# A change to a kernel

A Trainium2 kernel in raw Bass. Each change is traced through the code before it is run; then its result is given, and at the end why.

## The inputs

The reference program's inputs, by name, type and shape:

~~~text
x: float32 [3125, 256]
src: int32 [100000]
dst: int32 [100000]
edge_attr_128: float32 [100000, 128]
edge_weight: float32 [100000]
edge_weight_n2: float32 [100000]
L0_gnn_W1: float32 [256, 256]
L0_gnn_W2: float32 [256, 256]
L1_gnn_Wn: float32 [256, 256]
L1_gnn_bn: float32 [256]
L1_gnn_We: float32 [256, 128]
L1_gnn_be: float32 [256]
L1_gnn_attn: float32 [1, 1, 256]
L2_gnn_gamma: float32 [256]
L2_gnn_beta: float32 [256]
L2_gnn_W_in: float32 [256, 256]
L2_gnn_b_in: float32 [256]
L2_gnn_W_out: float32 [256, 256]
L2_gnn_b_out: float32 [256]
L2_gnn_W_x2i: float32 [512, 512]
L2_gnn_b_x2i: float32 [512]
L2_gnn_W_h2h: float32 [256, 512]
L3_gnn_W_conv: float32 [256, 128]
L3_gnn_b_conv: float32 [128]
L3_gnn_W_lin: float32 [128, 64]
L3_gnn_b_lin: float32 [64]
L3_gnn_W_dec1: float32 [64, 128]
L3_gnn_b_dec1: float32 [128]
L3_gnn_W_dec2: float32 [128, 256]
L3_gnn_b_dec2: float32 [256]
~~~

## The kernel

This version passes the check below. Parts that the changes do not touch are left out, as marked.

~~~python
import concourse.bass as bass
from concourse import mybir
from contextlib import ExitStack
fp32 = mybir.dt.float32
bf16 = mybir.dt.bfloat16
i32 = mybir.dt.int32
ALU = mybir.AluOpType
ACT = mybir.ActivationFunctionType
AX = mybir.AxisListType
ds = bass.ds
N = 3125
E = 100000
D = 256
DE = 128
P = 125
NB = N // P
EC = E // P
L = 128
BUCKETS = NB * NB
G = 8
RING = 4
PARTS = 4
W = G // PARTS
NC = (E + BUCKETS * (L - 1)) // L + (G - 1) * NB
NC = -(-NC // G) * G
NG = NC // G
NT = -(-NG // RING)
NGA = (NT + 1) * RING
NCA = NGA * G
F = 8
SRC, DST, WIN, WOUT, EDGE = range(5)
TS = 128
# ... lines 33 to 35 left out
class Steps:
    def __init__(self, sems, unroll, amount=1, i0=0):
        self.sems, self.unroll, self.amount, self.i0 = sems, unroll, amount, i0
    def from_turn(self, i0):
        return Steps(self.sems, self.unroll, self.amount, i0)
    def sem(self, j):
        return self.sems[j % len(self.sems)]
# ... lines 43 to 45 left out
    def after(self, eng, i, j):
        eng.wait_ge(self.sem(j), (self._count(i, j) + 1) * self.amount)
    def freed(self, eng, i, j):
        eng.wait_ge(self.sem(j), self._count(i, j) * self.amount)
class Chain:
    def __init__(self, eng, sem, start=0):
        self.eng, self.sem, self.start, self.n = eng, sem, start, 0
    def __call__(self, ins):
        self.n += 1
        ins.then_inc(self.sem, 1)
        self.eng.wait_ge(self.sem, self.start + self.n)
class Scope:
    def __init__(self, nc, ctx, tag):
        self.nc, self.ctx, self.tag = nc, ctx, tag
        self.sems = []
        self.regs = {}
    def sb(self, name, shape, dt=fp32):
        return self.ctx.enter_context(self.nc.sbuf_tensor(f"{self.tag}_{name}", shape, dt))
    def ps(self, name, shape, dt=fp32):
        return self.ctx.enter_context(self.nc.psum_tensor(f"{self.tag}_{name}", shape, dt))
    def sem(self, name):
        self.sems.append(self.ctx.enter_context(self.nc.semaphore(f"{self.tag}_{name}")))
        return self.sems[-1]
    def registers(self, eng, name):
        if (eng, name) not in self.regs:
            self.regs[eng, name] = [self.ctx.enter_context(eng.register(f"{self.tag}_{name}{n}")) for n in range(G)]
        return self.regs[eng, name]
# ... lines 73 to 80 left out
def phase_order(nc, k, src, dst, w_in, w_out, edge_attr, we, be, attn):
    ctx = ExitStack()
    with ctx:
# ... lines 84 to 98 left out
        with ExitStack() as inner:
# ... lines 100 to 118 left out
            row = a.sb("row", [1, NCA])
            rq = a.sb("rq", [1, NCA])
            pT = a.ps("pT", [128, 16, 128])
            pM = a.ps("pM", [128, 512])
            pK = a.ps("pK", [128, 512])
            pR = a.ps("pR", [128, 1024])
            loaded, consts, filled = a.sem("loaded"), a.sem("consts"), a.sem("filled")
            dve_chain, keyed, hot, turned = a.sem("dve_chain"), a.sem("keyed"), a.sem("hot"), a.sem("turned")
            copied, stored, counted, summed, m4ed = (a.sem(n) for n in ("copied", "stored", "counted", "summed", "m4ed"))
# ... lines 128 to 130 left out
            with nc.Block() as block:
# ... lines 132 to 152 left out
                def _(pool):
# ... lines 154 to 165 left out
                    nc.gpsimd.memset(k["ident"][:, :], 0.0).then_inc(pool_chain, 1)
# ... lines 167 to 169 left out
                    made(nc.gpsimd.affine_select(out=k["ident"][:, :], in_=k["ident"][:, :], compare_op=ALU.not_equal,
# ... lines 171 to 176 left out
                def _(dve):
# ... lines 178 to 184 left out
                    for raw, blk, f in ((raws, sblk, SRC), (rawd, dblk, DST)):
# ... lines 186 to 191 left out
                    for blk, oh in ((sblk, ohs), (dblk, ohd)):
                        v.tensor_tensor(oh[:, :, :], blk[:, :].unsqueeze(2).to_broadcast([P, EC, NB]),
                                        io25[:, :].unsqueeze(1).to_broadcast([P, EC, NB]), ALU.is_equal).then_inc(hot, 1)
                    dve.wait_ge(counted, 1)
                    v.tensor_copy(m4[:, :], pM[0:4 * NB, 0:4 * NB]).then_inc(m4ed, 1)
                    dve.wait_ge(summed, 1)
                    chain(v.tensor_copy(tot[:, :], pK[0:NB, 0:NB]))
                    chain(v.tensor_scalar(nch[:, :], tot[:, :], (L - 1) / 2.0, 1.0 / L, ALU.add, ALU.mult))
# ... lines 200 to 202 left out
                    chain(v.tensor_scalar(grp[:, :], inc[:, NB - 1:NB], (G - 1) / 2.0, 1.0 / G, ALU.add, ALU.mult))
# ... lines 204 to 208 left out
                    chain(v.tensor_scalar(turns[:, :], pK[0:1, 128 + NB:129 + NB], (RING - 1) / 2.0, 1.0 / RING, ALU.add, ALU.mult))
# ... lines 210 to 213 left out
                    chain(v.scalar_tensor_tensor(first[:, :], g0[:, :].to_broadcast([NB, NB]), float(G), first[:, :], ALU.mult, ALU.add))
                    chain(v.tensor_scalar(base[:, :], first[:, :], float(L), None, ALU.mult))
# ... lines 216 to 221 left out
                    for h in range(4):
                        w = NCA // 4
                        dve.wait_ge(rowed, h + 1)
                        chain(v.tensor_copy(row[:, h * w:(h + 1) * w], pR[0:1, (h % 2) * 512:(h % 2) * 512 + w]))
                        dve.sem_inc(packed, 1)
                    chain(v.tensor_scalar(row[:, :], row[:, :], -1.0, None, ALU.add))
                    chain(v.tensor_scalar(rq[:, :], row[:, :], -float(NB // 2), 1.0 / NB, ALU.add, ALU.mult))
                    chain(v.tensor_scalar(rq[:, :], rq[:, :], MAGIC, None, ALU.add))
                    chain(v.tensor_scalar(rq[:, :], rq[:, :], -MAGIC, None, ALU.add))
                    chain(v.scalar_tensor_tensor(row[:, :], rq[:, :], -float(NB), row[:, :], ALU.mult, ALU.add))
                    chain(v.tensor_scalar(k["tile_at"][:, :], row[:, :], float(TS), None, ALU.mult))
                    chain(v.tensor_scalar(k["parts_at"][SRC][:, :], row[:, :], 3.0, None, ALU.mult))
                    chain(v.tensor_scalar(k["parts_at"][DST][:, :], rq[:, :], 3.0, None, ALU.mult))
                @block.scalar
                def _(act):
# ... lines 237 to 239 left out
                    for t in range(2):
                        act.wait_ge(turned, t + 1)
                        nc.scalar.copy(keyt[:, t, :, :], pT[0:100, 8 * t:8 * t + 8, 0:P]).then_inc(copied, 1)
                @block.tensor
                def _(pe):
                    t_ = nc.tensor
                    pe.wait_ge(spread, 1)
                    for t in range(2):
                        t_.matmul(pK[0:P, 384:512], attnb[:, t, :], we_sb[:, t, :], start=(t == 0), stop=(t == 1))
                    for t in range(2):
                        ins = t_.matmul(pM[0:P, 256:257], attnb[:, t, :], bec[:, t:t + 1], start=(t == 0), stop=(t == 1))
                    ins.then_inc(vdone, 1)
                    pe.wait_ge(keyed, 1)
                    for t, what in enumerate((key, dblk)):
                        for q in range(8):
                            ins = t_.transpose(pT[0:100, 8 * t + q, 0:P], what[:, 100 * q:100 * q + 100], k["ident"][0:P, 0:P])
                        ins.then_inc(turned, 1)
                    pe.wait_ge(hot, 2)
                    t_.matmul(pM[0:4 * NB, 0:4 * NB], k["zeros_bf"][0:P, 0:4 * NB], k["zeros_bf"][0:P, 0:4 * NB],
                              start=True, stop=False, skip_group_check=True)
                    with pe.Fori(0, EC // 8) as i:
                        for j in range(2):
                            c = 8 * i + 4 * j
                            t_.matmul(pM[0:4 * NB, 0:4 * NB], ohd[:, ds(c, 4), :].rearrange("p a b -> p (a b)"),
                                      ohs[:, ds(c, 4), :].rearrange("p a b -> p (a b)"),
                                      start=False, stop=False, skip_group_check=True)
                    t_.matmul(pM[0:4 * NB, 0:4 * NB], k["zeros_bf"][0:P, 0:4 * NB], k["zeros_bf"][0:P, 0:4 * NB],
                              start=False, stop=True, skip_group_check=True).then_inc(counted, 1)
                    pe.wait_ge(m4ed, 1)
                    for j in range(4):
                        ins = t_.matmul(pK[0:NB, 0:NB], k["ident"][0:4 * NB, NB * j:NB * j + NB],
                                        m4[:, NB * j:NB * j + NB], start=(j == 0), stop=(j == 3))
                    ins.then_inc(summed, 1)
                    pe.wait_ge(grouped, 1)
                    t_.matmul(pK[0:1, 128:128 + NB + 1], grp[:, :], ptri[:, 0:NB + 1], start=True, stop=True)
                    t_.matmul(pK[0:NB, 256:257], ptri[:, 0:NB], grp[:, :], start=True, stop=True).then_inc(prefixed, 1)
                    pe.wait_ge(listed, 1)
                    for h in range(4):
# ... lines 278 to 280 left out
                        t_.matmul(pR[0:1, (h % 2) * 512:(h % 2) * 512 + w], k["ones"][0:NB, 0:1],
                                  acc[:, h * w:(h + 1) * w], start=True, stop=True).then_inc(rowed, 1)
            clear_semaphores(nc, a)
        with ExitStack() as inner:
# ... lines 285 to 301 left out
            pK = b.ps("pK", [128, 512])
            pL = b.ps("pL", [128, 2, 512])
            loaded = b.steps("loaded", 2, 2, 16)
            hot = b.steps("hot", 2, 2)
# ... lines 306 to 311 left out
            dve_chain, passed = b.sem("dve_chain"), b.sem("passed")
            slots = k["slots"].rearrange("l c f -> (l c) f")
            PER = 13
            with nc.Block() as block:
                @block.sync
                def _(sp):
# ... lines 318 to 320 left out
                    with sp.Fori(0, EC // C // 2) as i:
                        for h in range(2):
                            ranked.freed(sp, i, h)
                            hot.freed(sp, i, h)
# ... lines 325 to 329 left out
                def _(dve):
# ... lines 331 to 334 left out
                    with dve.Fori(0, EC // C // 2) as i:
                        for h in range(2):
# ... lines 337 to 345 left out
                            dve.sem_inc(hot.sem(h), 1)
# ... lines 347 to 351 left out
                            chain(v.tensor_reduce(col[:, h, :], prod[:, h, :, :], AX.X, ALU.add))
# ... lines 353 to 358 left out
                            chain(v.tensor_reduce(pos[:, h, :], hit[:, h, :, :], AX.X, ALU.add))
                            chain(v.tensor_tensor(pos[:, h, :], pos[:, h, :], rank[:, h, :], ALU.add))
                            chain(v.tensor_scalar(chk[:, h, :], pos[:, h, :], -(L - 1) / 2.0, 1.0 / L, ALU.add, ALU.mult))
                            chain(v.tensor_scalar(chk[:, h, :], chk[:, h, :], MAGIC, None, ALU.add))
                            chain(v.tensor_scalar(chk[:, h, :], chk[:, h, :], -MAGIC, None, ALU.add))
                            chain(v.scalar_tensor_tensor(pos[:, h, :], chk[:, h, :], -float(L), pos[:, h, :], ALU.mult, ALU.add))
# ... lines 365 to 380 left out
                def _(pe):
                    t_ = nc.tensor
                    t_.matmul(pK[0:NB, 0:NB], k["ident"][0:NB, 0:NB], base[:, :], start=True, stop=False,
                              skip_group_check=True).then_inc(counted, 1)
                    with pe.Fori(0, EC // C // 2) as i:
                        for h in range(2):
                            g = 2 * i + h
                            hot.after(pe, i, h)
                            placed.freed(pe, i, h)
                            for j in range(C):
                                pe.wait_ge(copied, g * C + j + 1)
                                t_.matmul(pK[0:NB, 0:NB], ohd[:, h, j, :], ohs[:, h, j, :], start=False, stop=False,
                                          skip_group_check=True).then_inc(counted, 1)
                                ins = t_.matmul(pL[0:P, h, NB * j:NB * j + NB], ohdT[:, h, j * P:(j + 1) * P], pre[:, h, j, :],
# ... lines 395 to 397 left out
                def _(pool):
                    with pool.Fori(0, EC // C // 2) as i:
                        for h in range(2):
                            placed.after(pool, i, h)
                            staged.after(pool, i, h)
                            pool.sem_inc(passed, 1)
# ... lines 404 to 410 left out
class Norm:
    CHAINED = 5
    def __init__(self, s):
        self.stats, self.mv = s.sb("stats", [P, 2, 6]), s.sb("mv", [P, 2, 2])
        self.ve, self.sd, self.rs = s.sb("ve", [P, 2]), s.sb("sd", [P, 2]), s.sb("rs", [P, 2])
        self.shifted = s.steps("shifted")
        self.rooted = s.steps("rooted")
        self.passed = s.sem("passed")
    def on_dve(self, nc, dve, chain, i, j, r, y):
        h, v = j % 2, nc.vector
        chain(v.bn_stats(self.stats[:, h, :], r))
        dve.sem_inc(self.passed, 1)
        chain(v.bn_aggr(self.mv[:, h, :], self.stats[:, h, :]))
        chain(v.tensor_scalar(self.ve[:, h:h + 1], self.mv[:, h, 1:2], EPS, None, ALU.add))
        dve.sem_inc(self.shifted.sem(j), 1)
        self.rooted.after(dve, i, j)
        chain(v.reciprocal(self.rs[:, h:h + 1], self.sd[:, h:h + 1]))
        chain(v.tensor_scalar(y, r, self.mv[:, h, 0:1], self.rs[:, h:h + 1], ALU.subtract, ALU.mult))
    def on_act(self, nc, act, i, j):
        h = j % 2
        self.shifted.after(act, i, j)
        nc.scalar.activation(self.sd[:, h:h + 1], self.ve[:, h:h + 1], ACT.Sqrt).then_inc(self.rooted.sem(j), 1)
def load_rows(sp, rows, sem):
    for tile, vector in rows:
        sp.dma_start(tile[:, :], vector.partition_broadcast(P)).then_inc(sem, 16)
def group_range(eng, k, d):
    g0 = eng.value_load(k["group_start"][0:1, ds(d, 1)], min_val=0, max_val=NG - 1)
    g1 = eng.value_load(k["group_start"][0:1, ds(d + 1, 1)], min_val=1, max_val=NG)
    return g0, g1
def tiles_of(ps):
    return ps[0:P, 0:NB * TS].rearrange("p (s q) -> p s q", q=TS)
def word(k, c, f):
# ... lines 443 to 453 stand in the diff
                         skip_group_check=True)
class Ring:
    def __init__(self, s, parts):
        self.parts = parts
        self.buf = s.sb("ring", [L, RING, len(parts), G * P], bf16)
        self.landed = [s.sem(f"landed{r}") for r in range(RING)]
        self.arrived, self.passed = s.sem("arrived"), s.sem("ring_passed")
    def on_sp(self, sp, k, read):
        hot = k["hot"]
        def load(g, j):
            for n, part in enumerate(self.parts):
                sp.dma_start(self.buf[:, j % RING, n, :], hot[ds(g, 1), :, part, :].rearrange("o p n -> (o p) n")
                             ).then_inc(self.landed[j % RING], 16)
        n = 16 * len(self.parts)
        for j in range(RING - 1):
            load(j, j)
        with sp.Fori(0, turns_of(sp, k)) as i:
            for j in range(RING):
                g = RING * i + j
                for sem in read:
                    sp.wait_ge(sem, g)
                load(g + RING - 1, j + RING - 1)
                sp.wait_ge(self.landed[j], n * i + n)
                sp.sem_inc(self.arrived, 1)
        turns = turns_of(sp, k)
        for j in range(RING - 1):
            sp.wait_ge(self.landed[j], n * turns + n)
        sp.sem_inc(self.passed, 1)
    def part(self, g, n, c0=0, c1=G):
        return self.slot(g % RING, n, c0, c1)
    def slot(self, r, n, c0, c1):
        return self.buf[:, ds(r, 1), n, c0 * P:c1 * P].rearrange("p a n -> p (a n)")
def phase_adjacency(nc, k):
    ctx = ExitStack()
    with ctx:
        s = Scope(nc, ctx, "adj")
# ... lines 490 to 499 stand in the diff
            @block.sync
            def _(sp):
                sp.dma_start(k["edges"][:, :, :], k["slots"]).then_inc(loaded, 16)
                turns = turns_of(sp, k)
                with sp.Fori(0, turns + 1) as i:
                    for j in range(RING):
                        g = RING * i + j
                        sp.wait_ge(hot, g + 1)
                        sp.dma_start(k["hot"][ds(g, 1)].rearrange("o p t n -> (o p) (t n)"),
                                     ring[:, j, :, :].rearrange("p t n -> p (t n)")).then_inc(saved[j], 16)
                turns = turns_of(sp, k)
                for j in range(RING):
                    sp.wait_ge(saved[j], 16 * turns + 16)
# ... lines 513 to 519 stand in the diff
                        g = RING * i + j
                        dve.wait_ge(used, g + 1)
                        dve.wait_ge(saved[j], 16 * i)
                        for c in range(G):
                            for f in (SRC, DST):
                                ins = nc.vector.tensor_scalar(ring[:, j, f, c * P:(c + 1) * P], k["iota_bf"][:, :],
# ... lines 526 to 531 stand in the diff
                dve.wait_ge(ended, 1)
            @block.scalar
            def _(act):
                with act.Fori(0, NB // 5) as i:
                    for j in range(5):
                        d = 5 * i + j
                        g1 = act.value_load(k["group_start"][0:1, ds(d + 1, 1)], min_val=1, max_val=NG)
                        act.wait_ge(used, g1 + RING)
                        act.wait_ge(stored[j % 2], 16 * (i * len(range(j % 2, 5, 2)) + j // 2))
                        nc.scalar.copy(T[:, j % 2, :, :], tiles_of(ps)[:, :, 0:P]).then_inc(moved, 1)
                        act.wait_ge(moved, d + 1)
                        act.dma_start(k["counts"][ds(d, 1)].rearrange("o p n -> (o p) n"),
                                      T[:, j % 2, :, :].rearrange("p s q -> p (s q)")).then_inc(stored[j % 2], 16)
                act.wait_ge(shifted, 1)
                nc.scalar.activation(root[:, :], deg[:, :], ACT.Sqrt).then_inc(rooted, 1)
                act.wait_ge(stored[0], 16 * 15)
                act.wait_ge(stored[1], 16 * 10)
            @block.tensor
# ... lines 550 to 576 stand in the diff
    ctx = ExitStack()
    with ctx:
        s = Scope(nc, ctx, tag)
        ring = Ring(s, (part,))
        v3 = s.sb("v3", [P, NB, 3], bf16)
        rest = s.sb("rest", [P, NB])
        ident_bf = s.sb("ident_bf", [L, L], bf16)
        turned = s.sb("turned", [P, 2, G * L], bf16)
        pt = s.ps("pt", [128, 2, G * L])
        pz = s.ps("pz", [128, 2, 512])
        z = s.sb("z", [L, 2, 2 * G])
        split, chain_sem = s.sem("split"), s.sem("chain")
        flipped, copied = s.sem("flipped"), s.sem("copied")
        looked = s.steps("looked", 2, 2)
        finished = s.steps("finished", 2, 2)
        ended = s.sem("ended")
        with nc.Block() as block:
            @block.sync
            def _(sp):
                ring.on_sp(sp, k, [flipped])
            @block.tensor
            def _(pe):
                t_ = nc.tensor
                def turn(g, j):
                    pe.wait_ge(ring.arrived, g + 1)
                    pe.wait_ge(copied, g + 1)
                    for c in range(G):
                        ins = t_.matmul(pt[0:P, j % 2, L * c:L * c + L], ring.buf[:, j, 0, c * P:(c + 1) * P], ident_bf[:, :],
# ... lines 605 to 621 stand in the diff
                    for j in range(RING):
                        turn(RING * i + j, j)
                        if j > 0:
                            look(i, RING * i + j - 1, j - 1)
                    look(i, RING * i + RING - 1, RING - 1)
            @block.scalar
            def _(act):
                with act.Fori(0, turns_of(act, k)) as i:
                    for j in range(RING):
                        g = RING * i + j
                        act.wait_ge(flipped, g + 1)
                        if j < 2:
                            looked.freed(act, i, 1)
                        else:
                            looked.after(act, i, 0)
                        nc.scalar.copy(turned[:, j % 2, :], pt[0:P, j % 2, :]).then_inc(copied, 1)
            @block.vector
            def _(dve):
                v = nc.vector
                chain = Chain(dve, chain_sem)
                chain(v.tensor_copy(ident_bf[:, :], k["ident"][:, :]))
# ... lines 643 to 651 left out
                with dve.Fori(0, turns_of(dve, k)) as i:
                    for h in range(2):
                        g = RING * i + 2 * h
                        chain = Chain(dve, chain_sem, n + (2 * i + h) * per_turn)
                        looked.after(dve, i, h)
                        chain(v.tensor_reduce(z[:, h, :], pz[0:L, h, 0:6 * G].rearrange("p (c t) -> p c t", t=3), AX.X, ALU.add))
# ... lines 658 to 661 left out
def phase_greatest(nc, k, logit, greatest):
    ctx = ExitStack()
    with ctx:
        s = Scope(nc, ctx, "max")
        ring = Ring(s, (DST,))
        far = s.sb("far", [L, 2, 4 * P], bf16)
        top8 = s.sb("top8", [L, G, P])
        tops = s.sb("tops", [L, NB, P])
        ps = s.ps("ps", [128, 4096])
        read, chain_a, chain_d, topped, turned, passed = (
            s.sem(n) for n in ("read", "chain_a", "chain_d", "topped", "turned", "passed"))
        with nc.Block() as block:
            @block.sync
            def _(sp):
                ring.on_sp(sp, k, [read])
            @block.vector
            def _(dve):
                v = nc.vector
                with dve.Fori(0, NB) as d:
# ... lines 681 to 683 left out
                    dve.sem_inc(passed, 1)
                    with dve.Fori(g0, g1) as g:
                        c1 = Chain(dve, chain_a, g * 3)
                        dve.wait_ge(ring.arrived, g + 1)
                        for h in range(2):
                            ins = v.tensor_scalar(far[:, h, :], ring.part(g, 0, 4 * h, 4 * h + 4), -1.0, BIG, ALU.add, ALU.mult)
                            c1(ins) if h == 1 else None
                        dve.sem_inc(read, 1)
                        for c in range(G):
                            ins = v.scalar_tensor_tensor(top8[:, c, :], far[:, c // 4, (c % 4) * P:(c % 4 + 1) * P],
                                                         logit[:, ds(G * g + c, 1)], top8[:, c, :], ALU.add, ALU.max)
                        c1(ins)
                        c1(v.tensor_copy(far[0:1, 0, 0:1], far[0:1, 0, 0:1]))
                    chain(v.tensor_reduce(tops[:, ds(d, 1), :].rearrange("p a n -> p (a n)"),
                                          top8[:, :, :].rearrange("p j q -> p q j"), AX.X, ALU.max))
                dve.sem_inc(topped, 1)
                dve.sem_inc(read, RING)
                dve.wait_ge(turned, 1)
                v.tensor_reduce(greatest, ps[0:P, 0:NB * L].rearrange("p (b l) -> p b l", l=L), AX.X, ALU.max).then_inc(topped, 1)
                dve.wait_ge(topped, 2)
            @block.tensor
            def _(pe):
                pe.wait_ge(topped, 1)
                for b in range(NB):
                    ins = nc.tensor.transpose(ps[0:P, L * b:L * b + L], tops[:, b, :], k["ident"][:, :])
                ins.then_inc(turned, 1)
        clear_semaphores(nc, s)
def phase_weighted(nc, k, tag, by_dst, table, width, weight, make):
    ctx = ExitStack()
    with ctx:
        s = Scope(nc, ctx, tag)
        ring = Ring(s, (SRC, DST))
        lf, rf = (SRC, DST) if by_dst else (DST, SRC)
        left, right = s.sb("left", [L, PARTS, W, P]), s.sb("right", [L, PARTS, W, P])
        H = s.sb("H", [P, NB, width])
        T = [s.sb(f"T{h}", [P, NB, P]) for h in range(2)]
        ps = s.ps("ps", [128, 4096])
        loaded, moved, last_moved = s.sem("loaded"), s.sem("moved"), s.sem("last_moved")
        left_ready, right_ready, used = (s.steps(n, PARTS, PARTS) for n in ("left", "right", "used"))
        half = 12 if by_dst else 16
        summed, read = (s.sem("summed"), s.sem("read")) if by_dst else (None, None)
        pairs = -(-NB // 2)
        multiplied, added = (None, None) if by_dst else (s.steps("multiplied", 2, pairs), s.steps("added", 2, pairs))
        product = (lambda h, n=width: ps[0:P, 3584 - 512 * (h % 2):3584 - 512 * (h % 2) + n])
        s.read = read
        hooks = make(s)
        def blocks(eng, step):
            for d in range(3):
                step(d, d % 2, min(d, 2))
            with eng.Fori(0, (NB - 3) // 2) as i:
                for j in range(2):
                    step(2 * i + 3 + j, (j + 1) % 2, 2)
        def tiles_full(eng, g1):
            for f in range(PARTS):
                used.freed(eng, g1, f)
        def tiles_free(eng, d, n):
            if n == 2 and by_dst:
                eng.wait_ge(summed, d - 1)
            elif n == 2:
                for h in range(2):
                    multiplied.freed(eng, d - 1, h)
        with nc.Block() as block:
            @block.sync
            def _(sp):
                sp.dma_start(H[:, :, :], table.rearrange("b p n -> p b n")).then_inc(loaded, 16)
                ring.on_sp(sp, k, [left_ready.sem(PARTS - 1), right_ready.sem(PARTS - 1)])
            @block.tensor
            def _(pe):
                t_ = nc.tensor
                def multiply(d, h, after_last):
                    if by_dst:
                        pe.wait_ge(moved, 2 * d + 2)
                        if not isinstance(d, int) or d > 0:
                            pe.wait_ge(read, d)
                        for q in range(NB):
                            ins = t_.matmul(product(0), T[h][:, q, :], H[:, q, :], start=(q == 0), stop=(q == NB - 1))
                        ins.then_inc(summed, 1)
                        return
                    pe.wait_ge(moved, 2 * d + 2)
                    for r in range(pairs):
                        if r == 1:
                            pe.wait_ge(last_moved, after_last)
                        if not isinstance(d, int) or d + r // 2 > 0:
                            added.freed(pe, d, r)
                        for q in range(2 * r, min(2 * r + 2, NB)):
                            ins = t_.matmul(product(r, 2 * D)[:, q % 2 * D:q % 2 * D + D], T[h][:, q, :],
                                            H[:, ds(d, 1), :].rearrange("p a n -> p (a n)"), start=True, stop=True)
                        ins.then_inc(multiplied.sem(r), 1)
                def step(d, h, n):
                    g0, g1 = group_range(pe, k, d)
                    if n > 0:
                        pe.wait_ge(moved, 2 * d)
                    if n == 2 and not by_dst:
# ... lines 777 to 792 stand in the diff
            @block.scalar
            def _(act):
                def widen(g):
                    r = act.snap(g % RING, min_val=0, max_val=RING - 1)
                    act.wait_ge(ring.arrived, g + 1)
                    for f in range(PARTS):
                        used.freed(act, g, f)
                        nc.scalar.copy(left[:, f, :, :].rearrange("p c n -> p (c n)"), ring.slot(r, lf, W * f, W * f + W)
                                       ).then_inc(left_ready.sem(f), 1)
                def take(d):
                    act.wait_ge(summed, d + 1)
                    nc.scalar.copy(hooks["rows"](act, d), product(0)).then_inc(read, 1)
                def step(d, h, n):
                    g0, g1 = group_range(act, k, d)
                    widen(g0)
                    if n == 2 and by_dst:
                        take(d - 2)
                    with act.Fori(g0 + 1, g1) as g:
                        widen(g)
                    tiles_full(act, g1)
                    tiles_free(act, d, n)
                    nc.scalar.copy(T[h][:, 0:half, :], tiles_of(ps)[:, 0:half, 0:P]).then_inc(moved, 1)
# ... lines 815 to 817 left out
                act.drain().then_inc(left_ready.sem(PARTS - 1), RING)
# ... lines 819 to 823 left out
            def _(dve):
# ... lines 825 to 830 left out
                def step(d, h, n):
                    g0, g1 = group_range(dve, k, d)
                    with dve.Fori(g0, g1) as g:
                        r = dve.snap(g % RING, min_val=0, max_val=RING - 1)
                        dve.wait_ge(ring.arrived, g + 1)
                        for f in range(PARTS):
                            used.freed(dve, g, f)
                            v.tensor_tensor(right[:, f, :, :], ring.slot(r, rf, W * f, W * f + W).rearrange("p (c n) -> p c n", n=P),
                                            weight(G * g + W * f, W).unsqueeze(2).to_broadcast([L, W, P]), ALU.mult
# ... lines 840 to 842 left out
                    if by_dst:
                        v.tensor_copy(T[h][:, half:NB, :], tiles_of(ps)[:, half:NB, 0:P]).then_inc(moved, 1)
# ... lines 845 to 847 left out
                    v.tensor_copy(T[h][:, NB - 1, :], tiles_of(ps)[:, NB - 1, 0:P]).then_inc(last_moved, 1)
                    v.tensor_copy(T[h][:, half:NB - 1, :], tiles_of(ps)[:, half:NB - 1, 0:P]).then_inc(moved, 1)
# ... lines 850 to 856 left out
                dve.drain().then_inc(right_ready.sem(PARTS - 1), RING)
# ... lines 858 to 869 left out
def phase_attended(nc, k, x1, x2):
    PER = 9
    def make(s):
        b = {n: s.sb(n, [P, w]) for n, w in (("den", 1), ("stats", 6), ("mv", 2), ("ve", 1), ("sd", 1), ("rs", 1), ("r", D), ("y", D))}
        X = s.sb("X", [P, NB, D])
        sums = s.sb("sums", [P, D + 1])
        xin, varied, rooted, finished, stored, chain_sem, passed = (
            s.sem(n) for n in ("xin", "varied", "rooted", "finished", "stored", "chain", "passed"))
        def pool(pool):
            pool.dma_start(X[:, :, :], x1.rearrange("b p n -> p b n")).then_inc(xin, 16)
# ... lines 880 to 885 left out
        def act(act, d):
            act.wait_ge(varied, d + 1)
            nc.scalar.activation(b["sd"][:, :], b["ve"][:, :], ACT.Sqrt).then_inc(rooted, 1)
        def dve(dve, d):
# ... lines 890 to 896 left out
            chain(v.tensor_tensor(r, r, X[:, ds(d, 1), :].rearrange("p a n -> p (a n)"), ALU.add))
            chain(v.bn_stats(stats, r))
            dve.sem_inc(passed, 1)
# ... lines 900 to 902 left out
            dve.wait_ge(rooted, d + 1)
# ... lines 904 to 911 left out
def phase_gated_in(nc, k, table):
# ... lines 913 to 925 left out
    phase_weighted(nc, k, "gin", True, table, D, lambda c, n: k["edges"][:, ds(c, n), WIN], make)
def phase_gated_out(nc, k, table):
# ... lines 928 to 938 left out
    phase_weighted(nc, k, "gou", False, table, D, lambda c, n: k["edges"][:, ds(c, n), WOUT], make)
def phase_gemm(nc, k, tag, src, kc, weights, width, out, out_width, rows, chained, epilogue, prepare=None):
# ... lines 941 to 944 left out
    with ctx:
# ... lines 946 to 951 left out
        pt = s.ps("pt", [128, 2, 512])
        po = s.ps("po", [128, 2, 512])
        ready, chain_sem, prepared = s.sem("ready"), s.sem("chain"), s.sem("prepared")
        n_ready = 16 * (len(weights) + len(rows))
        with nc.Block() as block:
            @block.sync
            def _(sp):
# ... lines 959 to 961 left out
                with sp.Fori(0, 5) as i:
                    for j in range(5):
                        st["turned"].freed(sp, i + i0, j)
                        sp.dma_start(x[:, j % 2, :], src[ds(5 * i + j, 1)].rearrange("o p n -> (o p) n")).then_inc(st["loaded"].sem(j), 16)
# ... lines 966 to 974 left out
            def _(act):
                with act.Fori(0, 5) as i:
                    for j in range(5):
                        st["turned"].after(act, i + i0, j)
# ... lines 979 to 982 left out
            def _(pe):
                t_ = nc.tensor
                def turn(i, j):
                    st["loaded"].after(pe, i + i0, j)
                    st["copied"].freed(pe, i + i0, j)
                    for t in range(kc):
                        ins = t_.transpose(pt[:, j % 2, 128 * t:128 * t + P], x[:, j % 2, 128 * t:128 * t + 128], k["ident"][0:P, 0:P])
                    ins.then_inc(st["turned"].sem(j), 1)
                def multiply(i, j):
                    st["copied"].after(pe, i + i0, j)
                    st["finished"].freed(pe, i + i0, j)
                    for t in range(kc):
                        ins = t_.matmul(po[0:P, j % 2, 0:width], xt[:, j % 2, t, :], w[:, t, :], start=(t == 0), stop=(t == kc - 1))
# ... lines 996 to 1018 left out
def phase_apply(nc, k, tag, table, width, out, rows, chained, epilogue, resid=None, norm=False):
# ... lines 1020 to 1023 left out
    with ctx:
# ... lines 1025 to 1027 left out
        X = s.sb("X", [P, NB, D]) if resid is not None else None
# ... lines 1029 to 1031 left out
        po = s.ps("po", [128, 2, 512])
# ... lines 1033 to 1035 left out
        with nc.Block() as block:
            @block.sync
            def _(sp):
                sp.dma_start(H[:, :, :], table.rearrange("b p n -> p b n")).then_inc(ready, 16)
                if resid is not None:
                    sp.dma_start(X[:, :, :], resid.rearrange("b p n -> p b n")).then_inc(ready, 16)
                load_rows(sp, [(tiles[name], vec) for name, vec in rows.items()], ready)
                with sp.Fori(0, 5) as i:
                    for j in range(5):
                        st["summed"].freed(sp, i + i0, j)
# ... lines 1046 to 1056 left out
            def _(pe):
                pe.wait_ge(ready, n_ready)
                with pe.Fori(0, 5) as i:
                    for j in range(5):
# ... lines 1061 to 1065 left out
                        ins.then_inc(st["summed"].sem(j), 1)
# ... lines 1067 to 1073 left out
            def _(dve):
                dve.wait_ge(ready, n_ready)
                with dve.Fori(0, 5) as i:
                    for j in range(5):
                        b = 5 * i + j
                        chain = Chain(dve, chain_sem, b * chained)
                        st["summed"].after(dve, i + i0, j)
                        st["stored"].freed(dve, i + i0, j)
                        at = (lambda A: A[:, ds(b, 1), :].rearrange("p a n -> p (a n)"))
                        t = tmp[:, j % 2, :]
                        chain(nc.vector.tensor_tensor(t, po[0:P, j % 2, 0:width], at(H), ALU.add))
                        epilogue(dve, chain, i, j, b, t, y[:, j % 2, :], tiles, at(X) if X is not None else None, nm)
# ... lines 1086 to 1088 left out
def phase_attention(nc, k, x1, x2):
    with ExitStack() as ctx:
        s = Scope(nc, ctx, "soft")
        k["prob"] = logit = s.sb("prob", [L, NCA])
        greatest = s.sb("greatest", [P, NB])
        diff = s.sb("diff", [L, 2, 2 * G])
        v = nc.vector
        def to_logits(dve, chain, z, g):
            c = G * g
            chain(v.tensor_tensor(z, z, k["edges"][:, ds(c, 2 * G), EDGE], ALU.add))
            chain(v.scalar_tensor_tensor(logit[:, ds(c, 2 * G)], z, 0.01, z, ALU.mult, ALU.max))
        def to_differences(dve, chain, z, g):
            chain(v.tensor_tensor(logit[:, ds(G * g, 2 * G)], logit[:, ds(G * g, 2 * G)], z, ALU.subtract))
# ... lines 1102 to 1105 left out
        phase_lookup(nc, k, "lmx", DST, greatest[:, :], 2, to_differences)
# ... lines 1107 to 1114 left out
def phase_batch_norm(nc, k, x2, gamma, beta):
    ctx = ExitStack()
    with ctx:
        s = Scope(nc, ctx, "bn")
        X, Q = s.sb("X", [P, NB, D]), s.sb("Q", [P, NB, D])
        mean, scale, root = s.sb("mean", [P, D]), s.sb("scale", [P, D]), s.sb("root", [P, D])
        gm, bt = s.sb("gm", [P, D]), s.sb("bt", [P, D])
        pm, pv = s.ps("pm", [P, D]), s.ps("pv", [P, D])
        loaded, meaned, centred, squared, varied, shifted, rooted, chain_sem, done, stored = (
            s.sem(n) for n in ("loaded", "meaned", "centred", "squared", "varied", "shifted", "rooted", "chain", "done", "stored"))
        with nc.Block() as block:
            @block.sync
            def _(sp):
                sp.dma_start(X[:, :, :], x2.rearrange("b p n -> p b n")).then_inc(loaded, 16)
# ... lines 1129 to 1133 left out
            def _(pe):
                pe.wait_ge(loaded, 48)
                for q in range(NB):
                    ins = nc.tensor.matmul(pm[:, :], k["ones"][0:P, :], X[:, q, :], start=(q == 0), stop=(q == NB - 1))
# ... lines 1138 to 1143 left out
            def _(act):
                act.wait_ge(centred, 1)
                nc.scalar.activation(Q[:, :, :], X[:, :, :], ACT.Square).then_inc(squared, 1)
                act.wait_ge(shifted, 1)
                nc.scalar.activation(root[:, :], scale[:, :], ACT.Sqrt).then_inc(rooted, 1)
            @block.vector
            def _(dve):
# ... lines 1151 to 1156 left out
                v.tensor_tensor(X[:, :, :], X[:, :, :], wide(mean), ALU.subtract).then_inc(centred, 1)
                dve.wait_ge(varied, 1)
                v.tensor_scalar(scale[:, :], pv[:, :], 1.0 / N, EPS, ALU.mult, ALU.add).then_inc(shifted, 1)
                dve.wait_ge(rooted, 1)
                chain(v.reciprocal(scale[:, :], root[:, :]))
                chain(v.tensor_tensor(scale[:, :], scale[:, :], gm[:, :], ALU.mult))
                chain(v.tensor_tensor(Q[:, :, :], X[:, :, :], wide(scale), ALU.mult))
                v.tensor_tensor(Q[:, :, :], Q[:, :, :], wide(bt), ALU.add).then_inc(done, 1)
        clear_semaphores(nc, s)
def phase_gates(nc, k, x2, w_x2i, b_x2i, w_h2h, x3):
    ctx = ExitStack()
    KC = 3 * D // 128
    with ctx:
# ... lines 1170 to 1173 left out
        X, Hn = s.sb("X", [P, NB, D]), s.sb("Hn", [P, NB, D])
# ... lines 1175 to 1177 left out
        pt, po = s.ps("pt", [128, 2, 1024]), s.ps("po", [128, 2, 512])
# ... lines 1179 to 1182 left out
        loaded, turned, copied, multiplied, finished, stored = (
            k["gemm_steps"][n].from_turn(i0) for n in ("loaded", "turned", "copied", "multiplied", "finished", "stored"))
        biased, gated = s.steps("biased"), s.steps("gated")
        PER = 5 + Norm.CHAINED
        with nc.Block() as block:
            @block.sync
            def _(sp):
# ... lines 1190 to 1192 left out
                sp.dma_start(X[:, :, :], x2.rearrange("b p n -> p b n")).then_inc(ready, 16)
                sp.dma_start(Hn[:, :, :], k["cat"][:, :, 2 * D:3 * D].rearrange("b p n -> p b n")).then_inc(ready, 16)
                with sp.Fori(0, 5) as i:
                    for j in range(5):
                        turned.freed(sp, i, j)
# ... lines 1198 to 1207 left out
            def _(pe):
                t_ = nc.tensor
                def turn(i, j):
                    loaded.after(pe, i, j)
                    copied.freed(pe, i, j)
                    for t in range(KC):
                        ins = t_.transpose(pt[:, j % 2, 128 * t:128 * t + P], x[:, j % 2, 128 * t:128 * t + 128], k["ident"][0:P, 0:P])
                    ins.then_inc(turned.sem(j), 1)
                pe.wait_ge(ready, 80)
                with pe.Fori(0, 5) as i:
                    turn(i, 0)
                    for j in range(5):
# ... lines 1220 to 1223 left out
                        for t in range(KC):
                            ins = t_.matmul(po[0:P, j % 2, :], xt[:, j % 2, t, :], w[:, t, :], start=(t == 0), stop=(t == KC - 1))
# ... lines 1226 to 1244 left out
            def _(dve):
                v = nc.vector
                dve.wait_ge(ready, 80)
                with dve.Fori(0, 5) as i:
                    for j in range(5):
                        b, h = 5 * i + j, j % 2
                        chain = Chain(dve, chain_sem, b * PER)
                        at = (lambda A: A[:, ds(b, 1), :].rearrange("p a n -> p (a n)"))
# ... lines 1253 to 1267 left out
def phase_decoder(nc, k, h3, w_lin, b_lin, w_dec1, b_dec1, w_dec2, b_dec2, x3, out):
    ctx = ExitStack()
    HID0, HID1 = w_lin.shape
    with ctx:
# ... lines 1272 to 1276 left out
        X = s.sb("X", [P, NB, D])
        r, y = s.sb("r", [P, 2, D]), s.sb("y", [P, 2, D])
        pt, pz, pd, po = (s.ps(n, [128, 2, 512]) for n in ("pt", "pz", "pd", "po"))
# ... lines 1280 to 1283 left out
        loaded, turned, copied, multiplied, finished, stored = (
# ... lines 1285 to 1287 left out
        with nc.Block() as block:
            @block.sync
            def _(sp):
# ... lines 1291 to 1296 left out
                sp.dma_start(X[:, :, :], x3.rearrange("b p n -> p b n")).then_inc(ready, 16)
# ... lines 1298 to 1310 left out
            def _(pe):
                t_ = nc.tensor
                def turn(i, j):
                    loaded.after(pe, i, j)
                    copied.freed(pe, i, j)
                    t_.transpose(pt[:, j % 2, 0:P], x[:, j % 2, :], k["ident"][0:P, 0:P]).then_inc(turned.sem(j), 1)
                pe.wait_ge(ready, 16 * 7)
                with pe.Fori(0, 5) as i:
                    turn(i, 0)
                    for j in range(5):
# ... lines 1321 to 1325 left out
                        t_.matmul(pz[0:HID1, h, 0:P], wl[:, :], ht[:, h, :], start=True, stop=True).then_inc(lined.sem(j), 1)
                        z_ready.after(pe, i, j)
                        d_ready.freed(pe, i, j)
                        t_.matmul(pd[0:HID0, h, 0:P], w1[:, :], zt[:, h, :], start=True, stop=True).then_inc(decoded.sem(j), 1)
                        d_ready.after(pe, i, j)
                        finished.freed(pe, i, j)
                        t_.matmul(po[0:P, h, 0:D], dt[:, h, :], w2[:, :], start=True, stop=True).then_inc(multiplied.sem(j), 1)
            @block.scalar
            def _(act):
                act.wait_ge(ready, 16 * 7)
                with act.Fori(0, 5) as i:
                    for j in range(5):
# ... lines 1338 to 1343 left out
                        nc.scalar.activation(zt[:, h, :], pz[0:HID1, h, 0:P], ACT.Identity, bias=bl[:, :]).then_inc(z_ready.sem(j), 1)
# ... lines 1345 to 1364 left out
def build_program(nc, a, out):
    ctx = ExitStack()
    with ctx:
        s = Scope(nc, ctx, "all")
        def dram(name, shape):
            return nc.dram_tensor(name, shape, fp32).ap()
        k = {
            "iota": s.sb("iota", [128, P]), "iota_bf": s.sb("iota_bf", [128, P], bf16),
            "ones": s.sb("ones", [128, P]), "zeros_bf": s.sb("zeros_bf", [128, 512], bf16),
            "ident": s.sb("ident", [128, 128]),
            "group_start": s.sb("group_start", [1, 32], i32), "tile_at": s.sb("tile_at", [1, NCA], i32),
            "parts_at": [s.sb(f"parts_at{f}", [1, NCA], i32) for f in (SRC, DST)],
            "dinv": s.sb("dinv", [P, NB]), "hs": s.sb("hs", [P, NB]),
            "hot": nc.dram_tensor("hot", [NGA, L, 2, G * P], bf16).ap(), "slots": dram("slots", [L, NCA, F]), "key_rows": dram("key_rows", [EC, P]), "dblk_rows": dram("dblk_rows", [EC, P]),
# ... lines 1379 to 1460 left out
~~~

## The check

Each version is built for the chip and then run in the instruction-level simulator with its race detector on. The run must end, and the outputs must be finite and agree with the reference within bounds. A version can fail by a data race, a semaphore race, a deadlock, NaN or inf, wrong values, a read of memory that it has not written, or a refusal by the build. The simulator fills memory that was never written with NaN and refuses most reads of bytes that still belong to an earlier tile.

## Change 1, to the kernel above

~~~diff
--- before.py
+++ after.py
@@ -443,11 +443,14 @@
     return k["edges"][:, ds(c, 1), f:f + 1].rearrange("p a b -> p (a b)")
 def turns_of(eng, k):
     return eng.value_load(k["group_start"][0:1, 30:31], min_val=1, max_val=NT)
-def load_offsets(eng, s, name, table, c, most):
-    regs = s.registers(eng, name)
-    for q in range(0, G, 4):
-        eng.load(regs[q:q + 4], table[0:1, ds(c + q, 4)])
-    return [eng.snap(r, min_val=0, max_val=most) for r in regs]
+class Offsets:
+    def __init__(self, eng, s, name, table, most):
+        self.eng, self.table, self.most = eng, table, most
+        self.regs = s.registers(eng, name)
+    def load(self, c, h):
+        self.eng.load(self.regs[4 * h:4 * h + 4], self.table[0:1, ds(c + 4 * h, 4)])
+    def four(self, h):
+        return [self.eng.snap(r, min_val=0, max_val=self.most) for r in self.regs[4 * h:4 * h + 4]]
 def zero_tiles(nc, k, ps):
     for q in range(7):
         nc.tensor.matmul(ps[:, 512 * q:512 * q + 512], k["zeros_bf"][:, 0:128], k["zeros_bf"][:, :], start=True, stop=False,
@@ -490,10 +493,11 @@
         T = s.sb("T", [P, 2, NB, P])
         ring = s.sb("ring", [L, RING, 2, G * P], bf16)
         deg, root = s.sb("deg", [P, NB]), s.sb("root", [P, NB])
-        ones_bf = s.sb("ones_bf", [L, 1], bf16)
+        row_bf = s.sb("row_bf", [L, NB * (NB + 1)], bf16)
+        row = s.sb("row", [NB, P])
         ps = s.ps("ps", [128, 4096])
-        started, loaded, hot, used, moved, summed, ended, rooted, shifted, passed = (
-            s.sem(n) for n in ("started", "loaded", "hot", "used", "moved", "summed", "ended", "rooted", "shifted", "passed"))
+        started, turned, loaded, hot, used, moved, summed, ended, rooted, shifted, passed = (
+            s.sem(n) for n in ("started", "turned", "loaded", "hot", "used", "moved", "summed", "ended", "rooted", "shifted", "passed"))
         saved = [s.sem(f"saved{r}") for r in range(RING)]
         stored = [s.sem(f"stored{r}") for r in range(2)]
         with nc.Block() as block:
@@ -513,7 +517,9 @@
                 sp.sem_inc(passed, 1)
             @block.vector
             def _(dve):
-                nc.vector.memset(ones_bf[:, :], 1.0).then_inc(started, 1)
+                nc.vector.memset(row_bf[:, :], 0.0).then_inc(started, 1)
+                dve.wait_ge(started, 1)
+                nc.vector.memset(row_bf[:, :].rearrange("p (d n) -> p d n", n=NB + 1)[:, :, 0:1], 1.0).then_inc(started, 1)
                 dve.wait_ge(loaded, 16)
                 with dve.Fori(0, turns_of(dve, k) + 1) as i:
                     for j in range(RING):
@@ -526,6 +532,9 @@
                                                               word(k, G * g + c, f), None, ALU.is_equal)
                         ins.then_inc(hot, 1)
                 dve.wait_ge(summed, 1)
+                nc.vector.tensor_reduce(row[:, :], ps[0:NB, 3584:3584 + G // 2 * P].rearrange("p (c n) -> p n c", n=P),
+                                        AX.X, ALU.add).then_inc(turned, 1)
+                dve.wait_ge(summed, 2)
                 nc.vector.tensor_scalar(deg[:, :], ps[0:P, 3584:3584 + NB], 1.0, None, ALU.add).then_inc(shifted, 1)
                 dve.wait_ge(rooted, 1)
                 nc.vector.reciprocal(k["dinv"][:, :], root[:, :]).then_inc(ended, 1)
@@ -550,27 +559,38 @@
             def _(pe):
                 t_ = nc.tensor
                 pe.sem_inc(used, RING)
-                pe.wait_ge(started, 1)
+                pe.wait_ge(started, 2)
                 t_.matmul(ps[0:P, 3584:4096], k["zeros_bf"][:, 0:P], k["zeros_bf"][:, :], start=True, stop=False,
                           skip_group_check=True)
+                at = Offsets(pe, s, "at", k["tile_at"], (NB - 1) * TS)
+                for h in range(2):
+                    at.load(0, h)
                 with pe.Fori(0, NB // 5) as i:
                     for j in range(5):
                         d = 5 * i + j
                         g0, g1 = group_range(pe, k, d)
                         zero_tiles(nc, k, ps)
                         with pe.Fori(g0, g1) as g:
-                            at = load_offsets(pe, s, "at", k["tile_at"], G * g, (NB - 1) * TS)
                             pe.wait_ge(hot, g + 1)
                             for c in range(G):
+                                if c % 4 == 0:
+                                    four = at.four(c // 4)
                                 left, right = (ring[:, ds(g % RING, 1), f, c * P:(c + 1) * P].rearrange("p a n -> p (a n)")
                                                for f in (SRC, DST))
-                                t_.matmul(ps[0:P, ds(at[c], P)], left, right, start=False, stop=False,
+                                t_.matmul(ps[0:P, ds(four[c % 4], P)], left, right, start=False, stop=False,
                                           skip_group_check=True)
-                                ins = t_.matmul(ps[0:P, ds(d + 3584, 1)], right, ones_bf[:, :], start=False, stop=False,
-                                                skip_group_check=True)
+                                if c % 4 == 3:
+                                    at.load(G * (g + 1), c // 4)
+                            for h in range(2):
+                                ins = t_.matmul(ps[0:NB, 3584:3584 + G // 2 * P], row_bf[:, ds(d * NB, NB)],
+                                                ring[:, ds(g % RING, 1), DST, h * G // 2 * P:(h + 1) * G // 2 * P
+                                                     ].rearrange("p a n -> p (a n)"),
+                                                start=False, stop=False, skip_group_check=True)
                             ins.then_inc(used, 1)
                         pe.wait_ge(moved, d + 1)
                 pe.drain().then_inc(summed, 1)
+                pe.wait_ge(turned, 1)
+                t_.transpose(ps[0:P, 3584:3584 + NB], row[:, :], k["ident"][0:NB, 0:NB]).then_inc(summed, 1)
                 pe.drain().then_inc(used, 2 * RING)
         clear_semaphores(nc, s)
 def phase_lookup(nc, k, tag, part, values, per_turn, finish, prepare=None):
@@ -605,17 +625,23 @@
                                         start=True, stop=True)
                     ins.then_inc(flipped, 1)
                 def look(i, g, j):
-                    at = load_offsets(pe, s, "at", k["parts_at"][part], G * g, (NB - 1) * 3)
                     pe.wait_ge(copied, g + 3)
                     if j % 2 == 0:
                         finished.freed(pe, i, j // 2)
                     v3f = v3[:, :, :].rearrange("p b n -> p (b n)")
                     for c in range(G):
                         o = (j % 2) * 3 * G + 3 * c
-                        ins = t_.matmul(pz[0:L, j // 2, o:o + 3], turned[:, j % 2, L * c:L * c + L], v3f[:, ds(at[c], 3)],
+                        if c % 4 == 0:
+                            four = at.four(c // 4)
+                        ins = t_.matmul(pz[0:L, j // 2, o:o + 3], turned[:, j % 2, L * c:L * c + L], v3f[:, ds(four[c % 4], 3)],
                                         start=True, stop=True)
+                        if c % 4 == 3:
+                            at.load(G * (g + 1), c // 4)
                     if j % 2 == 1:
                         ins.then_inc(looked.sem(j // 2), 1)
+                at = Offsets(pe, s, "at", k["parts_at"][part], (NB - 1) * 3)
+                for h in range(2):
+                    at.load(0, h)
                 pe.wait_ge(split, 1)
                 pe.sem_inc(copied, 2)
                 with pe.Fori(0, turns_of(pe, k)) as i:
@@ -777,16 +803,22 @@
                         added.freed(pe, d - 1, 1)
                     zero_tiles(nc, k, ps)
                     with pe.Fori(g0, g1) as g:
-                        at = load_offsets(pe, s, "at", k["tile_at"], G * g, (NB - 1) * TS)
                         for f in range(PARTS):
+                            if W * f % 4 == 0:
+                                four = at.four(W * f // 4)
                             left_ready.after(pe, g, f)
                             right_ready.after(pe, g, f)
                             for c in range(W):
-                                ins = t_.matmul(ps[0:P, ds(at[W * f + c], P)], left[:, f, c, :], right[:, f, c, :],
+                                ins = t_.matmul(ps[0:P, ds(four[(W * f + c) % 4], P)], left[:, f, c, :], right[:, f, c, :],
                                                 start=False, stop=False, skip_group_check=True)
                             ins.then_inc(used.sem(f), 1)
+                            if W * (f + 1) % 4 == 0:
+                                at.load(G * (g + 1), W * f // 4)
                     if n > 0:
                         multiply(d - 1, 1 - h, d + 1)
+                at = Offsets(pe, s, "at", k["tile_at"], (NB - 1) * TS)
+                for h in range(2):
+                    at.load(0, h)
                 pe.wait_ge(loaded, 16)
                 blocks(pe, step)
                 multiply(NB - 1, (NB - 1) % 2, NB)
~~~

### Trace

**Step 1. The diff, hunk by hunk.**
- Helper: `load_offsets` becomes class `Offsets`. `load(c, h)` fills four registers from `c + 4h`, and `four(h)` snaps them.
- `phase_adjacency` allocation: `ones_bf` goes. `row_bf` [128, 650] bf16, `row` [25, 125] fp32 and semaphore `turned` arrive.
- Adjacency DVE start: two memsets of `row_bf`, each incrementing `started`.
- Adjacency DVE end: after `summed` 1 it reduces PSUM columns 3584..4083 into `row` and increments `turned`. It then waits for `summed` 2 before `deg`.
- Adjacency PE: waits `started` 2, prefetches offsets, and issues two 500-column matmuls per group into bank 7. After the drain it waits for `turned`, transposes, increments `summed`, and only then drains and adds `2 * RING` to `used`.
- `phase_lookup`, PE: offsets are prefetched one group ahead.
- `phase_weighted`, PE: the same, in fours across the parts.

**Step 2. Is a prefetched offset the right one?** Before the loop, `load(0, 0)` and `load(0, 1)` fill registers 0..7 with chunks 0..7. In group g, `four(0)` is taken at c = 0 and `load(8(g+1), 0)` is issued at c = 3, after the fourth use. The second half follows at c = 4 and c = 7. At a boundary between blocks, the last group g1-1 has loaded group g1. The next block begins at `group_start[d+1]`, which is that same g1. The line that defines the first entry as 0 is not printed. Each use is snapped anew after its load, so no value is built straight from a rewritten register.

**Step 3. Bounds of the prefetch.** In adjacency and weighted, g is at most NG-1, so the load ends at 8·NG + 8. In lookup, g is at most 4·NT-1, ending at 32·NT + 8. NCA is 8·4·(NT+1) = 32·NT + 32, so both fit. `k["tile_at"][:, :]` and `k["parts_at"]` are written over their whole width in `phase_order`, so the bytes exist.

**Step 4. The parts in `phase_weighted`.** W = 2. At f = 0, `four(0)`; at f = 1, entries 2 and 3 are used, then `W * 2 % 4 == 0` loads half `2 // 4 = 0`. At f = 2, `four(1)`; at f = 3, entries 2 and 3, then half `6 // 4 = 1`. Indices agree with the old `at[W * f + c]`. In `look`, `at` is bound before the first call, and calls go g = 0, 1, 2, 3 and then 4 in order.

**Step 5. Does `row_bf` select row d?** Ones stand at 26k for k = 0..24. The slice for d covers 25d..25d+24. For d = 0 it holds index 0, column 0. For d = 12 it covers 300..324 and holds 312, column 12 (286 and 338 lie outside). For d = 24 it covers 600..624 and holds 624, column 24. So only output row d receives the counts. The second memset follows `dve.wait_ge(started, 1)`, and PE waits for 2, so both writes are ordered.

**Step 6. Shapes and PSUM of the new matmul.** The output is [25, 500] fp32, 2000 bytes, inside the 2 KiB of bank 7. The moving slices are 0..499 and 500..999 of DST. The opening `start=True` matmul zeros all 512 columns on 125 partitions, and `zero_tiles` touches only banks 0..6. The skill's PSUM page says a matmul without the first flag adds where the bit is set, which holds here. Both operands are bf16 in SBUF.

**Step 7. The reduction and the transpose.** The view `p (c n) -> p n c` with n = 125 gives [25, 125, 4]; the sum over c gives `row` [25, 125]. The transpose puts it at [125, 25], which is what `deg` reads. DVE reads bank 7 after the drain, PE writes it after `turned`, and DVE reads again after `summed` 2, so no two accesses of the bank overlap. Could the unclosed group in bank 7 object to a start? In `phase_weighted`, `product(1)` lies at 3072..3583, bank 6, where `zero_tiles` leaves `stop=False`, and that product starts without the skip flag; the same pattern is accepted there.

**Step 8. Who can reach `turned`?** PE now does, in order:
`pe.drain().then_inc(summed, 1)`, `pe.wait_ge(turned, 1)`, the transpose, `pe.drain().then_inc(used, 2 * RING)`.
DVE increments `turned` only after `with dve.Fori(0, turns_of(dve, k) + 1) as i` has ended. Inside that loop stands `dve.wait_ge(used, g + 1)` with g = 4i + j.

Let n be the number of real groups. PE supplies `sem_inc(used, RING)` = 4, then one per group, so `used` is 4 + n when PE reaches the new wait. The last trip of DVE has i = turns, j = 3, g = 4·turns + 3, and needs `used` ≥ 4·turns + 4. `turns` comes from `(x + 1.5) / 4` rounded to an integer, that is ceil(n/4).

With n = 4m, the need is 4m + 4 and the supply is 4m + 4: DVE finishes. With n = 4m - 1, turns = m, the need is 4m + 4 and the supply is 4m + 3: DVE stays. The missing increments are in the final `2 * RING`, which now stands behind `turned`. Previously nothing waited on DVE between the two drains.

**Step 9. What is n?** The input generator is not printed. There are 625 buckets for 100000 edges, 160 on average. If edges are spread at random, nearly every bucket needs two chunks of 128. A block d then has about 50 chunks, or ceil(50/8) = 7 groups, and 25 blocks give 175. A block drops to 6 groups only when at least two of its 25 buckets hold 128 edges or fewer, which is rare, so 174 is the near alternative.

For n = 175: turns = 44, the last wait asks for 180, and `used` holds 179. Walking the last trip: g = 176, 177 and 178 need 177, 178 and 179 and pass; g = 179 needs 180 and stops. For n = 174, `used` is 178 and g = 178 stops. Only a multiple of four, such as 172, escapes.

**Step 10. Does anything else raise `used`?** ACT only waits on it (`g1 + RING`, at most n + 4, satisfied). SP waits on `hot` and `saved`. SP needs `hot` for g = 179 and stays too. No printed increment comes from another engine.

**Step 11. Weighing.** The offset prefetch, the selector, shapes and PSUM ordering hold. The fault is a cycle: PE waits for `turned` from DVE, and DVE waits for `used` from PE. It depends on the group count, not on timing, and the likely count of 175 triggers it in `phase_adjacency`, before any output. The forecast is a hang; the remaining doubt is a count divisible by four.

Verdict before the run: it deadlocks (chance of passing: 6 in 100).

### Result

The version deadlocked.

~~~text
DeadlockException: Deadlock detected!
simulate(): machine quiescent with 8 timeline(s) still parked — deadlock:
  Core 0: PE waits for DVE, DVE waits for PE.
  The program has branches, so an instruction said to be still to come may never run.
  Core 0: PE is stuck at I-2929 (Matmult, kernel.py:593): adj_turned (Sem160) is 0 and must be >= 1. DVE I-1646 (TensorReduce, kernel.py:535) would add 1, but comes 69 instructions after I-1380, where DVE is stuck.
  Core 0: DVE is stuck at I-1380 (EventSemaphore, just before kernel.py:531): adj_used (Sem163) is 150 and must be >= 151. PE I-2930 (Drain, just after kernel.py:593) would add 8, but comes 1 instruction after I-2929, where PE is stuck.
  Core 0: PL is stuck at I-2944 (EventSemaphore, just before kernel.py:80): barrier_Pool_Activation_PE_DVE_SP_gather (Sem96) is 0 and must be >= 4. ACT I-2935 (Drain, just after kernel.py:555) would add 1, but comes 3 instructions after I-1814, where ACT is stuck; 151 more instructions would add to it.
  Core 0: SP is stuck at I-16457 (FusedRegOps, just before kernel.py:512): adj_hot (Sem162) is 150 and must be >= 151. DVE I-1238 (TensorScalarPtr, kernel.py:531) adds 1 on each pass of its loop, and DVE is stuck in that loop at I-1380; 3 more instructions would add to it.
  Core 0: ACT is stuck at I-1814 (Activation, kernel.py:555): adj_shifted (Sem168) is 0 and must be >= 1. DVE I-1648 (TensorScalarPtr, kernel.py:538) would add 1, but comes 70 instruction
~~~

## Trying a fix

Step 8 found this cycle: PE waits at I-2929 for adj_turned, DVE at I-1380 for adj_used 151 with 150 present, so 146 groups. The drain I-2930, worth 8, stands behind PE's wait; it must come ahead of `pe.wait_ge(turned, 1)`.

~~~diff
--- before.py
+++ after.py
@@ -590,7 +590,7 @@
                         pe.wait_ge(moved, d + 1)
                 pe.drain().then_inc(summed, 1)
+                pe.drain().then_inc(used, 2 * RING)
                 pe.wait_ge(turned, 1)
                 t_.transpose(ps[0:P, 3584:3584 + NB], row[:, :], k["ident"][0:NB, 0:NB]).then_inc(summed, 1)
-                pe.drain().then_inc(used, 2 * RING)
         clear_semaphores(nc, s)
 def phase_lookup(nc, k, tag, part, values, per_turn, finish, prepare=None):
~~~

With 8 added before the wait, `used` reaches 158, while DVE's last trip asks for at most 152. DVE then leaves its loop, reduces and raises `turned`. The early increment follows drained matmuls, so no ring slot is overwritten while PE reads it. The transpose is covered by `dve.wait_ge(summed, 2)`. What remains untested is the code that never ran: the bank 7 reduction, the transpose, and the prefetch in the later phases. These look sound. Chance of passing: 88 in 100.

The patched version passed the check.

The run confirms that the cycle is gone and that the bank 7 reduction and transpose pass behind it; the patched version was not run on a chip. No run tested the prefetch or selector alone. The patch cures the fault and gives up nothing: matmuls were already drained. "it must come ahead" is too strong: `pe.sem_inc(used, 3)` before the wait would by the counts cover any shortfall, which is at most 3, with the drain left last (not run).

## Why change 1 failed

A wait on another engine may not stand ahead of an increment which that engine needs before it can answer. The rule comes from the code and the message. Before the change, PE waited for nothing from DVE between its two drains, so the closing increments always came. A chip would hang too (not run): the waits depend only on counts, and the Trainium skill's page on debugging hangs lists unsatisfiable semaphore waits as a usual cause.

The trace in hindsight. Step 8 decided it. Step 9 is false in its count: "25 blocks give 175" with "174 is the near alternative"; the semaphore values give 146 groups. Hence "turns = 44, the last wait asks for 180" should for this input be 37 and 152, and DVE stops at g = 150. Step 10 repeats the guess in "SP needs `hot` for g = 179"; SP stops needing 151. Step 11 repeats it in "the likely count of 175". Step 9's "which is rare" does not fit this input either: 146 groups over 25 blocks is fewer than six a block on average. Step 9 rested on an input generator that is not printed, as it said. The result settles the doubt about a count divisible by four, since 146 is not. The patched version keeps the selector, prefetch and bank 7 reads of steps 2 to 7.

To carry over. When a new wait on another engine is placed in a queue, list the increments that now stand behind it. Then check, for every count that the input can give, counts that do not fill the last turn included, whether that engine needs them before it can answer.
